# A change to a kernel

A Trainium2 kernel in raw Bass. Each change is traced through the code before it is run; then its result is given, and at the end why.

## The inputs

From the reference program:

~~~python
kernel_name = 'mk_gnn_preln_d1_gnn_r64_7ba095'
~~~

The reference program's inputs, by name, type and shape:

~~~text
x: float32 [100000, 64]
src: int32 [25000]
dst: int32 [25000]
edge_attr_64: float32 [25000, 64]
L0_gnn_W1_f: float32 [192, 128]
L0_gnn_b1_f: float32 [128]
L0_gnn_W2_f: float32 [128, 128]
L0_gnn_b2_f: float32 [128]
L0_gnn_W1_r: float32 [192, 128]
L0_gnn_b1_r: float32 [128]
L0_gnn_W2_r: float32 [128, 128]
L0_gnn_b2_r: float32 [128]
L0_gnn_Wn1: float32 [192, 128]
L0_gnn_bn1: float32 [128]
L0_gnn_Wn2: float32 [128, 64]
L0_gnn_bn2: float32 [64]
~~~

## The kernel

This version passes the check below.

~~~python
from contextlib import ExitStack
import concourse.bass as bass
from concourse import mybir
F32 = mybir.dt.float32
I32 = mybir.dt.int32
ALU = mybir.AluOpType
ACT = mybir.ActivationFunctionType
AX = mybir.AxisListType
P = 128
EPS = 1e-5
class Step:
    def __init__(self, count, n, base=0, unroll=1, turn=None):
        self.count, self.n, self.base, self.unroll, self.turn = count, n, base, unroll, turn
    def number(self, k=0):
        return self.n + k if self.turn is None else self.turn * self.unroll + (self.base + self.n + k)
    def least(self, k=0):
        return self.base + self.n + k
    def there(self, k=0):
        return self.turn is not None or 0 <= self.n + k < self.count
    def of(self, size, k=0):
        use, place = divmod(self.n + k, size)
        if self.turn is None:
            return use, place
        return self.turn * (self.unroll // size) + (self.base // size + use), place
    def do(self, stage, k=0, ring=2):
        if self.there(k):
            stage(*self.of(2, k), *(self.of(ring, k) if ring != 2 else ()))
def run(eng, count, loops, behind, body):
    done = 0
    for begin, end, unroll in loops:
        assert begin % unroll == 0 and end % unroll == 0
        for n in range(done, begin):
            body(Step(count, n))
        with eng.Fori(0, (end - begin) // unroll) as turn:
            turn = eng.snap(turn)
            for n in range(unroll):
                body(Step(count, n, begin, unroll, turn))
        done = end
    for n in range(done, count + behind):
        body(Step(count, n))
def gnn_layer(nc, x, src, dst, edge_attr, W1_f, b1_f, W2_f, b2_f, W1_r, b1_r, W2_r, b2_r, Wn1, bn1, Wn2, bn2, out):
    N, D = x.shape
    E = src.shape[0]
    M = W2_f.shape[1]
    assert D == 64 and M == P
    SRC, DST = 0, 1
    JT = 2
    KB = 2 * JT
    NT = -(-E // (P * JT)) * JT
    NB = NT // JT
    PAIRS = NB // 2
    TB = NT // 2
    TAIL = E - (NT - 1) * P
    RING = 4
    assert NB % 2 == 0 and 0 < TAIL < P and TB < P
    SPARE = N
    PAD = SPARE + KB * P
    ROWS = -(-(PAD + 2 * P) // P) * P
    ZC = (ROWS - N) * M // P
    G = 8
    WIN = G * P
    NW = -(-N // WIN)
    NRING = 4
    LASTP = (N - (NW - 1) * WIN) // G
    KEPT = NW // NRING
    MORE = 10
    MORE_FROM = KEPT - MORE
    assert NW % 2 == 0 and N % G == 0 and G * D == 2 * KB * D and 2 * KEPT <= PAIRS and 4 * KEPT <= NB
    table = nc.dram_tensor("table", (ROWS, M), F32, kind="Internal").ap()
    numbers = nc.dram_tensor("numbers", (2, NT * P), I32, kind="Internal").ap()
    behind_nodes = table[N:ROWS, :].rearrange("r m -> (r m)").rearrange("(p c) -> p c", p=P)
    with ExitStack() as ctx:
        def sb(name, shape, dt=F32):
            return ctx.enter_context(nc.sbuf_tensor(name, shape, dt))
        def sem(name):
            return ctx.enter_context(nc.semaphore(name))
        def sems(name):
            return [sem(f"{name}{s}") for s in range(2)]
        bank = [ctx.enter_context(nc.psum_tensor(f"bank{b}", [P, 512], F32)) for b in range(8)]
        ident = sb("ident", [P, P])
        earlier = sb("earlier", [P, KB * P])
        spare = sb("spare", [P, KB])
        eps = sb("eps", [P, 1])
        zeros = sb("zeros", [P, ZC])
        w1_ends = sb("w1_ends", [P, 2, M])
        w1_edge = sb("w1_edge", [D, 2, M])
        w2 = sb("w2", [P, 2, M])
        w2t = sb("w2t", [P, 2, M])
        w2n = sb("w2n", [P, 2, M])
        wn1_agg = sb("wn1_agg", [P, M])
        wn1_h = sb("wn1_h", [P, 2, M])
        wn2 = sb("wn2", [P, D])
        b1 = sb("b1", [P, 2])
        b2 = sb("b2", [P, 2])
        b2_wide = sb("b2_wide", [P, 2, P])
        b2n = sb("b2n", [P, KB, M])
        bn1_col = sb("bn1_col", [P, 1])
        bn2_col = sb("bn2_col", [P, 1])
        ends_int = sb("ends_int", [TB, 2, 2, P], I32)
        ends_row = sb("ends_row", [TB, 2, 2, P])
        ends_col = sb("ends_col", [P, NT, 2])
        def two(name, shape, dt=F32):
            return [sb(f"{name}{s}", [P] + shape, dt) for s in range(2)]
        edge_in = two("edge_in", [JT, D])
        others = two("others", [JT, 2, P], I32)
        ids = two("ids", [KB])
        gather_first = sb("gather_first", [P, NB * KB], I32)
        gather_at = [sb(f"gather_at{p}", [P, KB], I32) for p in range(RING)]
        got_even = sb("got_even", [P, PAIRS, KB * D])
        got_odd = [sb(f"got_odd{p}", [P, 1, KB * D]) for p in range(RING)]
        sums = two("sums", [KB])
        centred = two("centred", [KB, D])
        squares = two("squares", [KB, D])
        var = two("var", [KB])
        std = two("std", [KB])
        rstd = two("rstd", [KB])
        h_ends = two("h_ends", [KB, D])
        turned = two("turned", [JT * P])
        turned_edge = [sb(f"turned_edge{s}", [D, JT * P]) for s in range(2)]
        hidden = two("hidden", [2, JT * P])
        message = two("message", [KB, M])
        same = two("same", [KB, KB * P])
        junk = two("junk", [KB, KB * P], mybir.dt.bfloat16)
        before = two("before", [KB])
        to_spare = two("to_spare", [KB])
        moved = two("moved", [KB])
        scatter_at = two("scatter_at", [KB], I32)
        to_send = two("to_send", [KB, M])
        nx = [sb(f"nx{p}", [P, G, D]) for p in range(NRING)]
        ntab = [same[p // 2][:, :, :].rearrange("p a b -> p (a b)")[:, p % 2 * G * M:(p % 2 + 1) * G * M]
                for p in range(NRING)]
        all_sums = sb("all_sums", [P, NW, G])
        all_rstd = sb("all_rstd", [P, NW, G])
        ncentred = two("ncentred", [G, D])
        nsquares = two("nsquares", [G, D])
        nvar = two("nvar", [G])
        nstd = two("nstd", [G])
        nh = [sb(f"nh{p}", [P, G, D]) for p in range(NRING)]
        nxh = [sb(f"nxh{p}", [P, G, D]) for p in range(NRING - 1)]
        kept_more = sb("kept_more", [P, MORE, G * D])
        nturned = two("nturned", [G // 2 * P])
        nhidden = two("nhidden", [G * P])
        nout = two("nout", [G, D])
        s_params = sem("params_in")
        s_wn1h = sem("wn1_h_in")
        s_padded = sem("pad_numbers_written")
        s_ends = sem("ends_in")
        s_numbers = sem("numbers_stored")
        s_zeros = sem("zeros_made")
        s_table0 = sem("behind_nodes_zeroed")
        s_filled = sem("constants_filled")
        s_const = sem("constants_ready")
        s_rowf = sem("ends_as_float")
        s_b2wide = sem("b2_widened")
        s_setup_pe = sem("setup_products")
        s_setup_ev = sem("setup_copied")
        s_edge_in = sems("edge_in_")
        s_others = sems("others_in_")
        s_gat = [sem(f"gather_at_ready{p}") for p in range(RING)]
        s_got = [sem(f"rows_gathered{p}") for p in range(RING)]
        s_got_even = sem("even_rows_gathered")
        s_first = sem("gather_first_ready")
        s_sums = sems("sums_ready")
        s_centred = sems("centred_ready")
        s_squared = sems("squares_ready")
        s_var = sems("var_ready")
        s_std = sems("std_ready")
        s_rstd = sems("rstd_ready")
        s_h = sems("h_ends_ready")
        s_turn = sems("transposed")
        s_turned = sems("turned_ready")
        s_l1 = sems("layer1_done")
        s_hidden = sems("hidden_ready")
        s_l2 = sems("layer2_done")
        s_message = sems("message_ready")
        s_ids = sems("ids_ready")
        s_same = sems("same_ready")
        s_before = sems("before_counted")
        s_tospare = sems("to_spare_ready")
        s_moved = sems("moved_ready")
        s_sat = sems("scatter_at_ready")
        s_joined = sems("joined")
        s_send = sems("to_send_ready")
        s_added = sems("rows_added")
        s_gathers_begun = sem("gathers_begun")
        s_scatters_begun = sem("scatters_begun")
        b_x = [sem(f"b_x_in{p}") for p in range(NRING)]
        b_sums = sems("b_sums_ready")
        b_centred = sems("b_centred_ready")
        b_squared = sems("b_squares_ready")
        b_var = sems("b_var_ready")
        b_std = sems("b_std_ready")
        b_rstd = sems("b_rstd_ready")
        b_h = sems("b_h_ready")
        b_turn = sems("b_transposed")
        b_turned = sems("b_turned_ready")
        b_product = sems("b_product_done")
        b_rows = sems("b_rows_ready")
        b_stored = sems("b_rows_stored")
        e_means = sem("e_scaled_means_ready")
        e_x = [sem(f"e_x_in{p}") for p in range(NRING)]
        e_h = sems("e_h_ready")
        e_xh = sems("e_x_plus_h")
        e_stored = [sem(f"e_x_plus_h_stored{p}") for p in range(NRING - 1)]
        n_x = [sem(f"n_x_plus_h_in{p}") for p in range(NRING - 1)]
        n_tab = [sem(f"n_table_in{p}") for p in range(NRING)]
        n_turned = sems("n_table_transposed")
        n_hidden = sems("n_hidden_ready")
        n_l2 = sems("n_layer2_done")
        n_biased = sems("n_layer2_biased")
        n_back = sems("n_layer2_transposed")
        n_out = sems("n_out_ready")
        n_stored = sems("n_stored")
        N_PARAMS = 16
        block = ctx.enter_context(nc.Block())
        def first(i):
            return isinstance(i, int) and i == 0
        def in_ring(w, k):
            place = w.of(NRING, k)[1]
            return not (place == NRING - 1 or place == 1 and MORE_FROM <= w.least(k) // NRING < KEPT)
        def skipped(w, k):
            return MORE if w.of(NRING, k)[1] == 1 and w.least(k) // NRING >= KEPT else 0
        def kept_slot(w, k):
            turn, place = w.of(NRING, k)
            if place == 1:
                return kept_more[:, bass.ds(turn - MORE_FROM, 1), :].rearrange("p a (g d) -> p (a g) d", d=D)
            return got_even[:, bass.ds(2 * turn, 2), :].rearrange("p a (g d) -> p (a g) d", d=D)
        @block.sync
        def _(sp):
            def param(to, of):
                sp.dma_start(to, of).then_inc(s_params, 16)
            def set_up():
                for k in range(NRING):
                    Step(NW, 0).do(load_x_begin, k, ring=NRING)
                for half in range(2):
                    sp.dma_start(wn1_h[half * D:(half + 1) * D, half, :], Wn1[M:M + D, :]).then_inc(s_wn1h, 16)
                sp.wait_ge(s_padded, 2)
                full = TB * P
                rest = (TB - 1) * P
                for end, a in ((SRC, src), (DST, dst)):
                    sp.dma_start(ends_int[:, end, 0, :], a[0:full].rearrange("(t p) -> t p", p=P)).then_inc(s_ends, 16)
                    sp.dma_start(ends_int[0:TB - 1, end, 1, :],
                                 a[full:full + rest].rearrange("(t p) -> t p", p=P)).then_inc(s_ends, 16)
                    sp.dma_start(ends_int[TB - 1:TB, end, 1, 0:TAIL],
                                 a[full + rest:E].rearrange("(t p) -> t p", t=1)).then_inc(s_ends, 16)
                param(w2[:, 0, :], W2_r)
                param(w2[:, 1, :], W2_f)
                param(wn1_agg[:, :], Wn1[0:M, :])
                param(b2[:, 0:1], b2_r.rearrange("(p a) -> p a", a=1))
                param(b2[:, 1:2], b2_f.rearrange("(p a) -> p a", a=1))
                param(w1_ends[:, 1, :], W1_f[0:2 * D, :])
                param(w1_ends[0:D, 0, :], W1_r[D:2 * D, :])
                param(w1_ends[D:2 * D, 0, :], W1_r[0:D, :])
                param(w1_edge[:, 0, :], W1_r[2 * D:3 * D, :])
                param(w1_edge[:, 1, :], W1_f[2 * D:3 * D, :])
                param(b1[:, 0:1], b1_r.rearrange("(p a) -> p a", a=1))
                param(b1[:, 1:2], b1_f.rearrange("(p a) -> p a", a=1))
                param(wn2[:, :], Wn2)
                param(bn1_col[:, :], bn1.rearrange("(p a) -> p a", a=1))
                for k in range(NRING, 6):
                    Step(NW, 0).do(load_x_begin, k, ring=NRING)
                for half in range(2):
                    param(bn2_col[half * D:(half + 1) * D, :], bn2.rearrange("(p a) -> p a", a=1))
                sp.wait_ge(s_ends, 6 * 16)
                for end in (SRC, DST):
                    sp.dma_start(numbers[end, :].rearrange("(b t p) -> t b p", b=2, p=P),
                                 ends_int[:, end, :, :]).then_inc(s_numbers, 16)
            def load(i, s):
                last = isinstance(i, int) and i == PAIRS - 1 and s == 1
                first_edge = (2 * i + s) * (JT * P)
                if not first(i):
                    sp.wait_ge(s_turn[s], i)
                    sp.wait_ge(s_same[s], i)
                if last:
                    sp.dma_start(edge_in[s][:, 0, :],
                                 edge_attr[first_edge:first_edge + P, :]).then_inc(s_edge_in[s], 16)
                    sp.dma_start(edge_in[s][0:TAIL, 1, :], edge_attr[first_edge + P:E, :]).then_inc(s_edge_in[s], 16)
                else:
                    sp.dma_start(edge_in[s][:, :, :], edge_attr[bass.ds(first_edge, JT * P), :]
                                 .rearrange("(j p) d -> p j d", p=P)).then_inc(s_edge_in[s], 16)
                for end in (SRC, DST):
                    sp.dma_start(others[s][:, :, end, :],
                                 numbers[end:end + 1, bass.ds(first_edge, JT * P)]
                                 .rearrange("a (j p) -> a j p", p=P).to_broadcast([P, JT, P])
                                 ).then_inc(s_others[s], 16)
            def node_rows(a, i, s):
                return a[bass.ds((2 * i + s) * WIN, WIN), :].rearrange("(p g) d -> p (g d)", g=G)
            def is_last(i, s):
                return isinstance(i, int) and 2 * i + s == NW - 1
            def last_rows(a):
                return a[(NW - 1) * WIN:N, :].rearrange("(p g) d -> p (g d)", g=G)
            def load_window(a, i, s, to, landed):
                if is_last(i, s):
                    sp.dma_start(to[0:LASTP, :], last_rows(a)).then_inc(landed, 16)
                else:
                    sp.dma_start(to, node_rows(a, i, s)).then_inc(landed, 16)
            def store_window(a, i, s, of, stored):
                if is_last(i, s):
                    sp.dma_start(last_rows(a), of[0:LASTP, :]).then_inc(stored, 16)
                else:
                    sp.dma_start(node_rows(a, i, s), of).then_inc(stored, 16)
            def flat(a):
                return a[:, :, :].rearrange("p g d -> p (g d)")
            def load_x_begin(i, s, turn, place):
                if not first(turn):
                    sp.wait_ge(b_centred[s], i - 1)
                load_window(x, i, s, flat(nx[place]), b_x[place])
            def store_rows(i, s):
                sp.wait_ge(b_rows[s], 2 * (i + 1))
                store_window(table[0:N, :], i, s, nhidden[s][:, :], b_stored[s])
            def begin(w):
                w.do(load_x_begin, 6, ring=NRING)
                w.do(store_rows, -1)
                if w.least() == 3:
                    sp.wait_ge(s_numbers, 32)
                    load(0, 0)
                    load(0, 1)
                    sp.wait_ge(s_zeros, 1)
                    sp.dma_start(behind_nodes, zeros[:, :]).then_inc(s_table0, 16)
            set_up()
            run(sp, NW, [(4, 88, 4)], 1, begin)
            def load_x_edge(i, s, turn, place):
                if not first(turn):
                    sp.wait_ge(e_xh[s], i - 1)
                else:
                    sp.wait_ge(b_centred[s], NW // 2)
                load_window(x, i, s, flat(nx[place]), e_x[place])
            def store_xh(w, k):
                if not w.there(k) or not in_ring(w, k):
                    return
                i, s = w.of(2, k)
                sp.wait_ge(e_xh[s], i + 1)
                place = w.of(NRING, k)[1]
                store_window(out, i, s, flat(nxh[place]), e_stored[place])
            def batch(w):
                if w.least() >= 2:
                    w.do(load)
                w.do(load_x_edge, 2, ring=NRING)
                store_xh(w, -1)
            for k in range(2):
                Step(NW, 0).do(load_x_edge, k, ring=NRING)
            run(sp, NB, [(4, MORE_FROM * NRING, 4), (MORE_FROM * NRING, 92, 4)], 1, batch)
            def load_xh(w, k):
                if not w.there(k) or not in_ring(w, k):
                    return
                i, s = w.of(2, k)
                turn, place = w.of(NRING, k)
                if not first(turn):
                    sp.wait_ge(n_out[s], i - 1)
                load_window(out, i, s, flat(nx[place]), n_x[place])
            def load_table(i, s, turn, place):
                if not first(turn):
                    sp.wait_ge(n_turned[s], 2 * (i - 1))
                load_window(table[0:N, :], i, s, ntab[place], n_tab[place])
            def store(i, s):
                sp.wait_ge(n_out[s], i + 1)
                store_window(out, i, s, flat(nout[s]), n_stored[s])
            for place, turns in ((0, KEPT + 1), (1, KEPT + 1 - MORE), (2, KEPT)):
                sp.wait_ge(e_stored[place], 16 * turns)
            for s in range(2):
                sp.wait_ge(e_xh[s], NW // 2)
            for k in range(NRING):
                load_xh(Step(NW, 0), k)
            for s in range(2):
                sp.wait_ge(s_added[s], 16 * KB * PAIRS)
            for k in range(3):
                Step(NW, 0).do(load_table, k, ring=NRING)
            def window(w):
                w.do(load_table, 3, ring=NRING)
                w.do(store, -2)
                if w.least() >= 2:
                    load_xh(w, 2)
            split = (MORE_FROM - 1) * NRING
            run(sp, NW, [(4, split, NRING), (split, 92, NRING)], 2, window)
            for s in range(2):
                sp.wait_ge(n_stored[s], 16 * (NW // 2))
        @block.gpsimd
        def _(pool):
            for end in (SRC, DST):
                pool.iota(ends_int[:, end, :, :], pattern=[[0, 2], [1, P]], base=PAD + end * P,
                          channel_multiplier=0).then_inc(s_padded, 1)
            pool.iota(spare[:, :], pattern=[[P, KB]], base=SPARE, channel_multiplier=1,
                      allow_small_or_imprecise_dtypes=True).then_inc(s_const, 1)
            pool.memset(ident[:, :], 0.0).then_inc(s_filled, 1)
            pool.memset(earlier[:, :], 1.0).then_inc(s_filled, 1)
            pool.wait_ge(s_filled, 2)
            pool.affine_select(out=ident[:, :], in_=ident[:, :], compare_op=ALU.not_equal, fill=1.0, base=0,
                               pattern=[[-1, P]], channel_multiplier=1).then_inc(s_const, 1)
            tail = earlier[:, (KB - 1) * P:]
            pool.affine_select(out=tail, in_=tail, compare_op=ALU.is_gt, fill=0.0, base=0,
                               pattern=[[-1, P]], channel_multiplier=1).then_inc(s_const, 1)
            def gather(to, numbers, landed, tiles=range(KB)):
                for k in tiles:
                    pool.indirect_dma_start(to[:, k * D:(k + 1) * D], None, x,
                                            bass.IndirectOffsetOnAxis(ap=numbers[:, k:k + 1], axis=0)
                                            ).then_inc(landed, 16)
            def scatter(i, s):
                pool.wait_ge(s_sat[s], i + 1)
                pool.wait_ge(s_send[s], i + 1)
                if s == 1:
                    pool.wait_ge(s_added[0], 16 * KB * (i + 1))
                elif not first(i):
                    pool.wait_ge(s_added[1], 16 * KB * i)
                else:
                    pool.wait_ge(s_table0, 16)
                    for q in range(2):
                        pool.wait_ge(b_stored[q], 16 * (NW // 2))
                pool.sem_inc(s_scatters_begun, 1)
                for k in range(KB):
                    pool.indirect_dma_start(table, bass.IndirectOffsetOnAxis(ap=scatter_at[s][:, k:k + 1], axis=0),
                                            to_send[s][:, k, :], None, compute_op=ALU.add).then_inc(s_added[s], 16)
            def gather_odd(w):
                pair = w.of(2, 2 * RING)[0]
                turn, place = w.of(2 * RING, 2 * RING)
                place //= 2
                half = w.n % 2
                if half == 0:
                    pool.wait_ge(s_gat[place], turn)
                    pool.wait_ge(s_centred[1], pair - RING + 1)
                    pool.sem_inc(s_gathers_begun, 1)
                gather(got_odd[place][:, 0, :], gather_at[place], s_got[place],
                       range(half * JT, (half + 1) * JT))
            pool.wait_ge(s_first, 1)
            for i in range(PAIRS):
                if i < RING:
                    gather(got_odd[i][:, 0, :], gather_first[:, (2 * i + 1) * KB:(2 * i + 2) * KB], s_got[i])
                gather(got_even[:, i, :], gather_first[:, 2 * i * KB:(2 * i + 1) * KB], s_got_even)
            def batch(w):
                w.do(scatter)
                if w.there(2 * RING):
                    gather_odd(w)
            run(pool, NB, [(8, 88, 2 * RING)], 0, batch)
        @block.scalar
        def _(act):
            def square(i, s):
                act.wait_ge(s_centred[s], i + 1)
                if not first(i):
                    act.wait_ge(s_var[s], i)
                act.activation(squares[s][:, :, :], centred[s][:, :, :], ACT.Square,
                               scale=D ** -0.5).then_inc(s_squared[s], 1)
            def root(i, s):
                act.wait_ge(s_var[s], i + 1)
                act.activation(std[s][:, :], var[s][:, :], ACT.Sqrt, bias=eps[:, 0:1]).then_inc(s_std[s], 1)
            def copy_turned(i, s):
                act.wait_ge(s_turn[s], i + 1)
                if not first(i):
                    act.wait_ge(s_l1[s], i)
                act.copy(turned[s][:, :], bank[s][:, 0:JT * P]).then_inc(s_turned[s], 1)
                act.copy(turned_edge[s][:, :], bank[s][0:D, JT * P:2 * JT * P]).then_inc(s_turned[s], 1)
            def relu(i, s):
                act.wait_ge(s_l1[s], i + 1)
                if not first(i):
                    act.wait_ge(s_l2[s], i)
                for end in (SRC, DST):
                    act.activation(hidden[s][:, end, :], bank[2 + s][:, end * JT * P:(end + 1) * JT * P], ACT.Relu,
                                   bias=b1[:, end:end + 1]).then_inc(s_hidden[s], 1)
            def copy_sums(i, s):
                act.wait_ge(s_joined[s], i + 1)
                if not first(i):
                    act.wait_ge(s_added[s], 16 * KB * i)
                act.copy(to_send[s][:, :, :].rearrange("p k m -> p (k m)"), bank[6 + s][:, :]).then_inc(s_send[s], 1)
            def h_window(w, groups):
                if not w.there():
                    return
                i, s = w.of(2)
                turn, place = w.of(NRING)
                if groups[0] == 0:
                    act.wait_ge(e_x[place], 16 * (turn + 1))
                    if not first(i):
                        act.wait_ge(e_xh[s], i)
                at = bass.ds(w.number(), 1)
                for g in groups:
                    last = act.activation(nh[s][:, g, :], nx[place][:, g, :], ACT.Relu,
                                          bias=all_sums[:, at, g:g + 1].rearrange("p a g -> p (a g)"),
                                          scale=all_rstd[:, at, g:g + 1].rearrange("p a g -> p (a g)"))
                if groups[-1] == G - 1:
                    last.then_inc(e_h[s], 1)
            def batch(w):
                w.do(root)
                w.do(relu, -1)
                h_window(w, range(G // 2))
                w.do(square, 1)
                w.do(copy_sums, -2)
                w.do(copy_turned)
                h_window(w, range(G // 2, G))
            def square_begin(i, s):
                act.wait_ge(b_centred[s], i + 1)
                if not first(i):
                    act.wait_ge(b_var[s], i)
                act.activation(nsquares[s][:, :, :], ncentred[s][:, :, :], ACT.Square,
                               scale=D ** -0.5).then_inc(b_squared[s], 1)
            def root_begin(i, s):
                act.wait_ge(b_var[s], i + 1)
                act.activation(nstd[s][:, :], nvar[s][:, :], ACT.Sqrt, bias=eps[:, 0:1]).then_inc(b_std[s], 1)
            def copy_begin(i, s):
                act.wait_ge(b_turn[s], i + 1)
                if not first(i):
                    act.wait_ge(b_product[s], i)
                act.copy(nturned[s][:, :], bank[s][:, :]).then_inc(b_turned[s], 1)
            def copy_rows(half):
                def copy(i, s):
                    act.wait_ge(b_product[s], i + 1)
                    if not first(i):
                        act.wait_ge(b_stored[s], 16 * i)
                    act.copy(nhidden[s][:, half * 512:(half + 1) * 512], bank[2 + 2 * s + half][:, :]
                             ).then_inc(b_rows[s], 1)
                return copy
            def begin(w):
                w.do(root_begin, 2)
                w.do(square_begin, 3)
                w.do(copy_begin, 1)
                w.do(copy_rows(0), -1)
                w.do(copy_rows(1), -1)
            for k in range(3):
                Step(NW, 0).do(square_begin, k)
                if k < 2:
                    Step(NW, 0).do(root_begin, k)
                if k == 0:
                    copy_begin(0, 0)
            run(act, NW, [(4, 92, 4)], 1, begin)
            act.wait_ge(s_params, 16 * N_PARAMS)
            square(0, 0)
            act.wait_ge(e_means, 1)
            run(act, NB, [(4, 96, 4)], 2, batch)
            def relu_nodes(i, s):
                act.wait_ge(n_turned[s], 2 * (i + 1))
                if not first(i):
                    act.wait_ge(n_l2[s], i)
                for odd in range(2):
                    act.activation(nhidden[s][:, odd * 512:odd * 512 + 512], bank[2 + 2 * s + odd][:, :], ACT.Relu,
                                   bias=bn1_col[:, 0:1]).then_inc(n_hidden[s], 1)
            def add_bias(i, s):
                act.wait_ge(n_l2[s], i + 1)
                if not first(i):
                    act.wait_ge(n_back[s], i)
                act.activation(nturned[s][:, :], bank[s][:, :], ACT.Identity,
                               bias=bn2_col[:, 0:1]).then_inc(n_biased[s], 1)
            def window(w):
                w.do(relu_nodes)
                w.do(add_bias, -1)
            run(act, NW, [(4, 96, 4)], 1, window)
        @block.tensor
        def _(pe):
            pe.wait_ge(s_const, 6)
            pe.wait_ge(s_rowf, 1)
            for end in (SRC, DST):
                for b in range(2):
                    c = (2 * end + b) * TB
                    last = pe.transpose(bank[6][:, c:c + TB], ends_row[:, end, b, :], ident[0:TB, 0:TB])
            last.then_inc(s_setup_pe, 1)
            pe.wait_ge(s_wn1h, 32)
            def turn_weights():
                pe.wait_ge(s_params, 16 * N_PARAMS)
                for end in (SRC, DST):
                    last = pe.transpose(bank[7][:, end * M:(end + 1) * M], w2[:, end, :], ident[:, :])
                last.then_inc(s_setup_pe, 1)
            def weight_products():
                pe.wait_ge(s_setup_ev, 3)
                pe.wait_ge(s_b2wide, 2)
                for end in (SRC, DST):
                    pe.matmul(bank[6][:, end * M:(end + 1) * M], w2t[:, end, :], wn1_agg[:, :], start=True, stop=True)
                for end in (SRC, DST):
                    last = pe.matmul(bank[6][:, (2 + end) * M:(3 + end) * M], b2_wide[:, end, :], wn1_agg[:, :],
                                     start=True, stop=True)
                last.then_inc(s_setup_pe, 1)
            def turn_begin(i, s, turn, place):
                pe.wait_ge(b_h[s], i + 1)
                if not first(i):
                    pe.wait_ge(b_turned[s], i)
                for q in range(G // 2):
                    last = pe.transpose(bank[s][:, q * P:(q + 1) * P],
                                        nh[place][:, 2 * q:2 * q + 2, :].rearrange("p g d -> p (g d)"), ident[:, :])
                last.then_inc(b_turn[s], 1)
            def product(i, s):
                pe.wait_ge(b_turned[s], i + 1)
                if not first(i):
                    pe.wait_ge(b_rows[s], 2 * i)
                for q in range(G // 2):
                    half, c = divmod(q * 2 * M, 512)
                    last = pe.matmul(bank[2 + 2 * s + half][:, c:c + 2 * M], nturned[s][:, q * P:(q + 1) * P],
                                     wn1_h[:, :, :].rearrange("p a m -> p (a m)"), start=True, stop=True)
                last.then_inc(b_product[s], 1)
            def begin(w):
                w.do(turn_begin, 1, ring=NRING)
                w.do(product)
                if w.least() == 1:
                    turn_weights()
                if w.least() == 3:
                    weight_products()
            turn_begin(0, 0, 0, 0)
            run(pe, NW, [(4, 96, 4)], 0, begin)
            for s in range(2):
                pe.wait_ge(b_rows[s], NW)
                pe.wait_ge(b_turned[s], NW // 2)
            pe.wait_ge(s_setup_ev, 6)
            def turn(i, s):
                if not first(i):
                    pe.wait_ge(s_turned[s], 2 * i)
                if isinstance(i, int) and i == PAIRS - 1 and s == 1:
                    pe.wait_ge(s_edge_in[s], 16 * (i + 2))
                else:
                    pe.wait_ge(s_edge_in[s], 16 * (i + 1))
                pe.wait_ge(s_h[s], i + 1)
                for j in range(JT):
                    pe.transpose(bank[s][:, j * P:(j + 1) * P],
                                 h_ends[s][:, 2 * j:2 * j + 2, :].rearrange("p k d -> p (k d)"), ident[:, :])
                for j in range(JT):
                    last = pe.transpose(bank[s][0:D, (JT + j) * P:(JT + j + 1) * P], edge_in[s][:, j, :], ident[:, :])
                last.then_inc(s_turn[s], 1)
            def layer1(i, s):
                pe.wait_ge(s_turned[s], 2 * (i + 1))
                if not first(i):
                    pe.wait_ge(s_hidden[s], 2 * i)
                for end in (SRC, DST):
                    c = end * JT * P
                    pe.matmul(bank[2 + s][:, c:c + JT * P], w1_ends[:, end, :], turned[s][:, 0:JT * P],
                              start=True, stop=False)
                    last = pe.matmul(bank[2 + s][:, c:c + JT * P], w1_edge[:, end, :], turned_edge[s][:, :],
                                     start=False, stop=True)
                last.then_inc(s_l1[s], 1)
            def layer2(i, s):
                if not first(i):
                    pe.wait_ge(s_message[s], i)
                for end in (SRC, DST):
                    pe.wait_ge(s_hidden[s], 2 * i + 1 + end)
                    for j in range(JT):
                        k = 2 * j + end
                        last = pe.matmul(bank[4 + s][:, k * M:(k + 1) * M], hidden[s][:, end, j * P:(j + 1) * P],
                                         w2n[:, end, :], start=True, stop=True)
                last.then_inc(s_l2[s], 1)
            def join(i, s):
                pe.wait_ge(s_message[s], i + 1)
                pe.wait_ge(s_same[s], i + 1)
                if not first(i):
                    pe.wait_ge(s_send[s], i)
                for k in range(KB):
                    for o in range(k, KB):
                        last = pe.matmul(bank[6 + s][:, k * M:(k + 1) * M], same[s][:, o, k * P:(k + 1) * P],
                                         message[s][:, o, :], start=(o == k), stop=(o == KB - 1))
                last.then_inc(s_joined[s], 1)
            def batch(w):
                w.do(join, -2)
                w.do(turn)
                w.do(layer2, -1)
                w.do(layer1)
            run(pe, NB, [(4, 96, 2)], 2, batch)
            for s in range(2):
                pe.wait_ge(s_send[s], PAIRS)
                pe.wait_ge(s_message[s], PAIRS)
                pe.wait_ge(s_turned[s], 2 * PAIRS)
            def turn_table(i, s, turn, place):
                pe.wait_ge(n_tab[place], 16 * (turn + 1))
                if not first(i):
                    pe.wait_ge(n_hidden[s], 2 * i)
                for odd in range(2):
                    for q in range(G // 2):
                        g = 2 * q + odd
                        last = pe.transpose(bank[2 + 2 * s + odd][:, q * P:(q + 1) * P],
                                            ntab[place][:, g * M:(g + 1) * M], ident[:, :])
                    last.then_inc(n_turned[s], 1)
            def layer2_nodes(i, s):
                if not first(i):
                    pe.wait_ge(n_biased[s], i)
                pe.wait_ge(n_hidden[s], 2 * (i + 1))
                for c in range(0, 512, 256):
                    for odd in range(2):
                        last = pe.matmul(bank[s][odd * D:(odd + 1) * D, c:c + 256], wn2[:, :],
                                         nhidden[s][:, odd * 512 + c:odd * 512 + c + 256], start=True, stop=True)
                last.then_inc(n_l2[s], 1)
            def turn_back(i, s):
                pe.wait_ge(n_biased[s], i + 1)
                if not first(i):
                    pe.wait_ge(n_out[s], i)
                for q in range(G // 2):
                    last = pe.transpose(bank[6 + s][:, q * P:(q + 1) * P], nturned[s][:, q * P:(q + 1) * P], ident[:, :])
                last.then_inc(n_back[s], 1)
            def window(w):
                w.do(turn_table, ring=NRING)
                w.do(turn_back, -2)
                w.do(layer2_nodes, -1)
            run(pe, NW, [(4, 96, 4)], 2, window)
        @block.vector
        def _(dve):
            dve.memset(eps[:, :], EPS).then_inc(s_const, 1)
            dve.memset(wn1_h[0:D, 1, :], 0.0).then_inc(s_const, 1)
            dve.memset(wn1_h[D:2 * D, 0, :], 0.0).then_inc(s_const, 1)
            def edge_columns():
                dve.memset(zeros[:, :], 0.0).then_inc(s_zeros, 1)
                dve.wait_ge(s_ends, 6 * 16)
                dve.tensor_copy(ends_row[:, :, :, :], ends_int[:, :, :, :]).then_inc(s_rowf, 1)
                dve.wait_ge(s_setup_pe, 1)
                for end in (SRC, DST):
                    dve.tensor_copy(ends_col[:, :, end], bank[6][:, 2 * end * TB:(2 * end + 2) * TB]
                                    ).then_inc(s_setup_ev, 1)
                dve.wait_ge(s_setup_ev, 2)
                dve.tensor_scalar(gather_first[:, :], ends[:, 0:NB * KB], float(N - 1), None, ALU.min
                                  ).then_inc(s_first, 1)
            def copy_turned_weights():
                dve.wait_ge(s_params, 16 * N_PARAMS)
                for end in (SRC, DST):
                    dve.tensor_copy(b2_wide[:, end, :], b2[:, end:end + 1].to_broadcast([P, P])).then_inc(s_b2wide, 1)
                dve.wait_ge(s_setup_pe, 2)
                dve.tensor_copy(w2t[:, :, :].rearrange("p a m -> p (a m)"), bank[7][:, 0:2 * M]).then_inc(s_setup_ev, 1)
            def copy_weight_products():
                dve.wait_ge(s_setup_pe, 3)
                dve.tensor_copy(w2n[:, :, :].rearrange("p a m -> p (a m)"), bank[6][:, 0:2 * M]).then_inc(s_setup_ev, 1)
                for j in range(JT):
                    dve.tensor_copy(b2n[:, 2 * j:2 * j + 2, :].rearrange("p a m -> p (a m)"),
                                    bank[6][:, 2 * M:4 * M]).then_inc(s_setup_ev, 1)
            ends = ends_col[:, :, :].rearrange("p t e -> p (t e)")
            def gather_rows(w):
                place = w.of(2 * RING, 2 * RING)[1] // 2
                dve.tensor_copy(gather_at[place][:, :], gather_first[:, bass.ds(w.number(2 * RING + 1) * KB, KB)]
                                ).then_inc(s_gat[place], 1)
            def centre(w, k):
                i, s = w.of(2, k)
                if s == 0:
                    rows = got_even[:, bass.ds(i, 1), :]
                else:
                    turn, place = w.of(2 * RING, k)
                    rows = got_odd[place // 2][:, :, :]
                    dve.wait_ge(s_got[place // 2], 16 * KB * (turn + 1))
                rows = rows.rearrange("p a (k d) -> p (a k) d", d=D)
                if not first(i):
                    dve.wait_ge(s_h[s], i)
                dve.tensor_reduce(sums[s][:, :], rows, AX.X, ALU.add).then_inc(s_sums[s], 1)
                dve.wait_ge(s_sums[s], i + 1)
                dve.scalar_tensor_tensor(out=centred[s][:, :, :], in0=sums[s][:, :].to_broadcast([P, KB, D]),
                                         scalar=-1.0 / D, in1=rows, op0=ALU.mult, op1=ALU.add
                                         ).then_inc(s_centred[s], 1)
            def match(i, s):
                if not first(i):
                    dve.wait_ge(s_sat[s], i)
                dve.tensor_copy(ids[s][:, :], ends[:, bass.ds((2 * i + s) * KB, KB)]).then_inc(s_ids[s], 1)
                dve.wait_ge(s_ids[s], i + 1)
                dve.wait_ge(s_others[s], 32 * (i + 1))
                if not first(i):
                    dve.wait_ge(s_joined[s], i)
                row = others[s][:, :, :, :].rearrange("p j e q -> p (j e q)")
                for o in range(KB):
                    w = (o + 1) * P
                    last = dve.tensor_scalar(same[s][:, o, 0:w], row[:, 0:w], ids[s][:, o:o + 1], None, ALU.is_equal)
                last.then_inc(s_same[s], 1)
            def variance(i, s):
                dve.wait_ge(s_squared[s], i + 1)
                dve.tensor_reduce(var[s][:, :], squares[s][:, :, :], AX.X, ALU.add).then_inc(s_var[s], 1)
            def targets(i, s):
                dve.wait_ge(s_same[s], i + 1)
                for k in range(KB):
                    w = (k + 1) * P
                    last = dve.tensor_tensor_reduce(junk[s][:, k, 0:w], same[s][:, k, 0:w], earlier[:, KB * P - w:],
                                                    1.0, 0.0, ALU.mult, ALU.add, before[s][:, k:k + 1])
                last.then_inc(s_before[s], 1)
                dve.tensor_tensor(to_spare[s][:, :], spare[:, :], ids[s][:, :], ALU.subtract).then_inc(s_tospare[s], 1)
                dve.wait_ge(s_before[s], i + 1)
                dve.wait_ge(s_tospare[s], i + 1)
                dve.scalar_tensor_tensor(out=moved[s][:, :], in0=before[s][:, :], scalar=1.0, in1=to_spare[s][:, :],
                                         op0=ALU.min, op1=ALU.mult).then_inc(s_moved[s], 1)
            def aim(i, s):
                dve.wait_ge(s_moved[s], i + 1)
                if not first(i):
                    dve.wait_ge(s_added[s], 16 * KB * i)
                dve.tensor_tensor(scatter_at[s][:, :], moved[s][:, :], ids[s][:, :], ALU.add).then_inc(s_sat[s], 1)
            def messages(i, s):
                dve.wait_ge(s_l2[s], i + 1)
                if not first(i):
                    dve.wait_ge(s_joined[s], i)
                dve.tensor_tensor(message[s][:, :, :].rearrange("p k m -> p (k m)"), bank[4 + s][:, :],
                                  b2n[:, :, :].rearrange("p k m -> p (k m)"), ALU.add).then_inc(s_message[s], 1)
            def normal(i, s):
                dve.wait_ge(s_std[s], i + 1)
                dve.reciprocal(rstd[s][:, :], std[s][:, :]).then_inc(s_rstd[s], 1)
                dve.wait_ge(s_rstd[s], i + 1)
                if not first(i):
                    dve.wait_ge(s_turn[s], i)
                dve.scalar_tensor_tensor(out=h_ends[s][:, :, :], in0=centred[s][:, :, :], scalar=0.0,
                                         in1=rstd[s][:, :].to_broadcast([P, KB, D]), op0=ALU.max, op1=ALU.mult
                                         ).then_inc(s_h[s], 1)
            def batch(w):
                w.do(variance)
                w.do(aim, -2)
                if w.there(1):
                    centre(w, 1)
                w.do(match, -1)
                w.do(normal)
                if w.n % 2 == 0 and w.there(2 * RING):
                    gather_rows(w)
                w.do(targets, -1)
                w.do(messages, -1)
                add_h(w, -1)
            def add_h(w, k):
                if not w.there(k):
                    return
                i, s = w.of(2, k)
                turn, place = w.of(NRING, k)
                dve.wait_ge(e_h[s], i + 1)
                if not in_ring(w, k):
                    to = kept_slot(w, k)
                else:
                    to = nxh[place][:, :, :]
                    if not first(turn):
                        dve.wait_ge(e_stored[place], 16 * (turn - skipped(w, k)))
                dve.tensor_tensor(to, nx[place][:, :, :], nh[s][:, :, :], ALU.add).then_inc(e_xh[s], 1)
            def of_window(a, i, s):
                return a[:, bass.ds(2 * i + s, 1), :].rearrange("p a g -> p (a g)")
            def sum_begin(i, s, turn, place):
                dve.wait_ge(b_x[place], 16 * (turn + 1))
                dve.tensor_reduce(of_window(all_sums, i, s), nx[place][:, :, :], AX.X, ALU.add).then_inc(b_sums[s], 1)
            def centre_begin(i, s, turn, place):
                dve.wait_ge(b_sums[s], i + 1)
                if not first(i):
                    dve.wait_ge(b_h[s], i)
                of_all = of_window(all_sums, i, s)
                dve.scalar_tensor_tensor(out=ncentred[s][:, :, :], in0=of_all.to_broadcast([P, G, D]),
                                         scalar=-1.0 / D, in1=nx[place][:, :, :], op0=ALU.mult, op1=ALU.add
                                         ).then_inc(b_centred[s], 1)
            def variance_begin(i, s):
                dve.wait_ge(b_squared[s], i + 1)
                dve.tensor_reduce(nvar[s][:, :], nsquares[s][:, :, :], AX.X, ALU.add).then_inc(b_var[s], 1)
            def invert_begin(i, s):
                dve.wait_ge(b_std[s], i + 1)
                dve.reciprocal(of_window(all_rstd, i, s), nstd[s][:, :]).then_inc(b_rstd[s], 1)
            def normal_begin(i, s, turn, place):
                dve.wait_ge(b_rstd[s], i + 1)
                of_all = of_window(all_rstd, i, s)
                if not first(turn):
                    dve.wait_ge(b_turn[s], i - 1)
                dve.scalar_tensor_tensor(out=nh[place][:, :, :], in0=ncentred[s][:, :, :], scalar=0.0,
                                         in1=of_all.to_broadcast([P, G, D]), op0=ALU.max, op1=ALU.mult
                                         ).then_inc(b_h[s], 1)
            def begin(w):
                w.do(sum_begin, 3, ring=NRING)
                w.do(variance_begin, 2)
                w.do(centre_begin, 3, ring=NRING)
                w.do(invert_begin, 2)
                w.do(normal_begin, 2, ring=NRING)
                if w.least() == 2:
                    copy_turned_weights()
                if w.least() == 92:
                    copy_weight_products()
            for k in range(3):
                if k == 1:
                    edge_columns()
                Step(NW, 0).do(sum_begin, k, ring=NRING)
                Step(NW, 0).do(centre_begin, k, ring=NRING)
                if k < 2:
                    Step(NW, 0).do(variance_begin, k)
                    Step(NW, 0).do(invert_begin, k)
                    Step(NW, 0).do(normal_begin, k, ring=NRING)
            run(dve, NW, [(4, 92, 4)], 0, begin)
            dve.wait_ge(s_setup_ev, 6)
            dve.wait_ge(s_const, 6)
            dve.wait_ge(s_got_even, 16 * KB * PAIRS)
            for s in range(2):
                dve.wait_ge(b_rstd[s], NW // 2)
            dve.scalar_tensor_tensor(out=all_sums[:, :, :], in0=all_sums[:, :, :], scalar=-1.0 / D,
                                     in1=all_rstd[:, :, :], op0=ALU.mult, op1=ALU.mult).then_inc(e_means, 1)
            centre(Step(NB, 0), 0)
            run(dve, NB, [(8, MORE_FROM * NRING, 2 * RING), (MORE_FROM * NRING, 88, 2 * RING)], 2, batch)
            def output(w, k):
                if not w.there(k):
                    return
                i, s = w.of(2, k)
                turn, place = w.of(NRING, k)
                if in_ring(w, k):
                    dve.wait_ge(n_x[place], 16 * (turn + 1 - skipped(w, k)))
                    xh = nx[place][:, :, :]
                else:
                    xh = kept_slot(w, k)
                dve.wait_ge(n_back[s], i + 1)
                if not first(i):
                    dve.wait_ge(n_stored[s], 16 * i)
                dve.tensor_tensor(nout[s][:, :, :], bank[6 + s][:, :].rearrange("p (g d) -> p g d", d=D), xh, ALU.add
                                  ).then_inc(n_out[s], 1)
            run(dve, NW, [(4, MORE_FROM * NRING, NRING), (MORE_FROM * NRING, 96, NRING)], 2,
                lambda w: output(w, -2))
_INS = ['x', 'src', 'dst', 'edge_attr_64', 'L0_gnn_W1_f', 'L0_gnn_b1_f', 'L0_gnn_W2_f', 'L0_gnn_b2_f',
        'L0_gnn_W1_r', 'L0_gnn_b1_r', 'L0_gnn_W2_r', 'L0_gnn_b2_r', 'L0_gnn_Wn1', 'L0_gnn_bn1', 'L0_gnn_Wn2',
        'L0_gnn_bn2']
def kernel(**inputs):
    import numpy as _np
    import concourse.bacc as _bacc
    from concourse import mybir as _mybir
    from concourse.bass_utils import run_bass_kernel_spmd as _run
    nc = _bacc.Bacc("TRN2", target_bir_lowering=False, num_devices=1)
    arrays, args = {}, []
    for name in _INS:
        a = _np.ascontiguousarray(inputs[name])
        arrays[f"in_{name}"] = a
        args.append(nc.dram_tensor(f"in_{name}", a.shape, _mybir.dt.from_np(a.dtype), kind="ExternalInput").ap())
    out = nc.dram_tensor("out_x", inputs["x"].shape, _mybir.dt.float32, kind="ExternalOutput").ap()
    gnn_layer(nc, *args, out)
    r = _run(nc, [arrays], core_ids=[0])
    return r.results[0]["out_x"]
~~~

## The check

Each version is built for the chip and then run in the instruction-level simulator with its race detector on. The run must end, and the outputs must be finite and agree with the reference within bounds. A version can fail by a data race, a semaphore race, a deadlock, NaN or inf, wrong values, a read of memory that it has not written, or a refusal by the build. The simulator fills memory that was never written with NaN and refuses most reads of bytes that still belong to an earlier tile. The race detector takes semaphore waits and drains, with what follows from them, as order. Queue order serves between TensorE's matmuls and transposes, except in the row-tile case below; on another engine it does not order a compute instruction's write after an earlier compute instruction's read, whatever the distance. It also counts as data races, when nothing orders them, two engines on one PSUM bank and 32-partition quadrant, reads included; two matmuls from different row tiles of one tiling mode into one bank and quadrant; and two Pool instructions in which different Q7 cores both read or both write the same 16 partitions, the cores being counted from each operand's start partition. A wait on an engine's compute instruction covers its earlier compute instructions. Most reads of SBUF or PSUM bytes last written under another tensor's name are refused, padding included.

## Change 1, to the kernel above

~~~diff
--- before.py
+++ after.py
@@ -52,6 +52,7 @@
     TB = NT // 2
     TAIL = E - (NT - 1) * P
     RING = 4
+    FLIGHT = 3
     assert NB % 2 == 0 and 0 < TAIL < P and TB < P
     SPARE = N
     PAD = SPARE + KB * P
@@ -421,10 +422,16 @@
                 gather(got_odd[place][:, 0, :], gather_at[place], s_got[place],
                        range(half * JT, (half + 1) * JT))
             pool.wait_ge(s_first, 1)
+            begun = 0
             for i in range(PAIRS):
                 if i < RING:
                     gather(got_odd[i][:, 0, :], gather_first[:, (2 * i + 1) * KB:(2 * i + 2) * KB], s_got[i])
-                gather(got_even[:, i, :], gather_first[:, 2 * i * KB:(2 * i + 1) * KB], s_got_even)
+                for k in range(KB):
+                    if begun >= FLIGHT:
+                        pool.wait_ge(s_got_even, 16 * (begun - FLIGHT + 1))
+                        pool.sem_inc(s_gathers_begun, 1)
+                    gather(got_even[:, i, :], gather_first[:, 2 * i * KB:(2 * i + 1) * KB], s_got_even, [k])
+                    begun += 1
             def batch(w):
                 w.do(scatter)
                 if w.there(2 * RING):
~~~

### Trace

1. Hunk one adds the constant `FLIGHT = 3`, with no tensor. Hunk two, on the Pool queue, sets `begun = 0` and replaces the one call that issued four even gathers per pair with four single-tile calls. From the fourth call on, each is preceded by `pool.wait_ge(s_got_even, 16 * (begun - FLIGHT + 1))` and `pool.sem_inc(s_gathers_begun, 1)`. It touches `got_even`, `gather_first`, `s_got_even` and `s_gathers_begun`; shapes and allocations stay the same.

2. Do the single-tile calls still fill the same bytes? `gather(..., [k])` runs its own loop once and writes `got_even[:, i, k*D:(k+1)*D]` from index column `2*i*KB + k`. For i = 0 the columns are 0 to 3. For i = 20 they are 160 to 163. For the last pair they are `2*(PAIRS-1)*KB` plus 0 to 3. The calls name the same destinations and indices as before, each destination once. The bytes of `gather_first` are ordered by `pool.wait_ge(s_first, 1)` ahead of the loop. The operands are unchanged and legal.

3. Does the total of `s_got_even` still match the Vector wait? Each gather adds 16, there are KB = 4 per pair, and Vector waits for `16 * KB * PAIRS`. The sum is 64 * PAIRS, so that wait still needs every even gather and `got_even` is complete when read.

4. Can the throttle stop itself? At `begun = 3` the threshold is 16 and three gathers, worth 48, have been issued. At `begun = 4` it is 32 with 64 issued. At `begun = 100` it is 1568 with 1600 issued. At the last call, `begun = 4*PAIRS - 1`, it is 64*PAIRS - 48 with 64*PAIRS - 16 issued. The required amount is always 32 below what was issued, and those gathers depend on nothing later. The loop moves on, and Vector and Pool form no cycle here, since `s_first` is the only Vector signal it needs.

5. Does the extra `sem_inc` disturb a waiter? `s_gathers_begun` is incremented in this loop and in `gather_odd`, both on Pool, and no printed line waits on it. That closes it.

6. Which increments can satisfy the new wait? At `begun = 3`, gathers 0, 1 and 2 have been issued with no wait between them, all with `.then_inc(landed, 16)` on the single `s_got_even`. The wait asks for 16 out of a possible 48. The Trainium skill's DMA page says the count is made of separate increments from up to 16 engines that finish independently, and that two DMAs in flight on one semaphore let a wait pass before the earlier one has landed. Thus 16 can be gather 0 alone, or a mixture of early increments from gathers 0, 1 and 2. The value does not identify a gather.

7. Might the shared Pool queue put these increments in order? The same page states that DMAs through one engine or queue are not ordered in completion, and nothing orders them across the 16 engines. Issue order therefore does not supply the missing order. At `begun = 4`, threshold 32 can again be met from gathers 0 to 3, 64 possible; the middle trip has 1568 against 1600. At every throttled call the wait sits at a partial value with three gathers possibly outstanding.

8. Is such a partial wait used elsewhere in the printed code? `s_got[place]` is waited at `16 * KB * (turn + 1)`, and `gather_odd` refills that place only after `s_centred[1]`, so all its issued increments are needed. `s_added[s]` is waited at multiples of `16 * KB`, each batch complete before the next on that semaphore. `s_ends` needs all `6 * 16`, and `s_params` needs all `16 * N_PARAMS`, whose calls number 16. `e_stored` and `n_stored` have one store in flight per semaphore. The new wait is the only one that asks for fewer than all outstanding DMA increments.

9. Does the ambiguity also corrupt data? No instruction reads a gather's result on the strength of the throttle: the next gather writes separate columns, and the Vector read takes the full count. No data race or wrong values follow.

10. The fault is confined to the semaphore: from the fourth even gather on, a wait can be met by different increments, whatever the schedule. Space, operands, totals and progress hold. The forecast is a semaphore race on `s_got_even`; the remaining doubt is whether the detector treats increments of one Pool queue as ordered.

Verdict before the run: it fails with a semaphore race (chance of passing: 14 in 100).

### Result

The version failed with a semaphore race.

~~~text
SemaphoreRace: Pool (I-932) waits for semaphore $125 even_rows_gathered >= 16, which can be met by Pool (I-924) (incremented it to 16) and also by Pool (I-930) (incremented it to 48): on hardware the wait may pass after either.
~~~

## Trying a fix

Step 6 found it: the message's wait `even_rows_gathered >= 16` is the throttle at `begun = 3`; I-924 fits gather 0 and I-930 gather 2, reaching 48. Each of the `FLIGHT` slots needs its own semaphore, so every wait takes all its issued increments; Vector must await every slot.

~~~diff
--- before.py
+++ after.py
@@ -160,5 +160,5 @@
         s_gat = [sem(f"gather_at_ready{p}") for p in range(RING)]
         s_got = [sem(f"rows_gathered{p}") for p in range(RING)]
-        s_got_even = sem("even_rows_gathered")
+        s_got_even = [sem(f"even_rows_gathered{p}") for p in range(FLIGHT)]
         s_first = sem("gather_first_ready")
         s_sums = sems("sums_ready")
@@ -428,8 +428,9 @@
                     gather(got_odd[i][:, 0, :], gather_first[:, (2 * i + 1) * KB:(2 * i + 2) * KB], s_got[i])
                 for k in range(KB):
-                    if begun >= FLIGHT:
-                        pool.wait_ge(s_got_even, 16 * (begun - FLIGHT + 1))
+                    turn, place = divmod(begun, FLIGHT)
+                    if turn > 0:
+                        pool.wait_ge(s_got_even[place], 16 * turn)
                         pool.sem_inc(s_gathers_begun, 1)
-                    gather(got_even[:, i, :], gather_first[:, 2 * i * KB:(2 * i + 1) * KB], s_got_even, [k])
+                    gather(got_even[:, i, :], gather_first[:, 2 * i * KB:(2 * i + 1) * KB], s_got_even[place], [k])
                     begun += 1
             def batch(w):
@@ -858,5 +859,6 @@
             dve.wait_ge(s_setup_ev, 6)
             dve.wait_ge(s_const, 6)
-            dve.wait_ge(s_got_even, 16 * KB * PAIRS)
+            for place in range(FLIGHT):
+                dve.wait_ge(s_got_even[place], 16 * len(range(place, KB * PAIRS, FLIGHT)))
             for s in range(2):
                 dve.wait_ge(b_rstd[s], NW // 2)
~~~

Before call `begun`, its slot has received exactly `begun // FLIGHT` gathers, and the wait asks for all of them, so no other increment can meet it. At most three even gathers stay in flight. The three Vector counts add up to `16 * KB * PAIRS`, which still covers all of `got_even`. Two more semaphores are needed; about 136 are declared, well below 256, though the reserved ones leave a small doubt. A second fault hidden behind the first is unlikely. Chance of passing: 92 in 100.

The patched version passed the check.

The pass confirms that one semaphore per slot, with Vector's three totals, closes the semaphore race, and that 136 declared semaphores fit; the patched version was not run on a chip. The patch cures the fault and adds no order beyond the pacing that the change set out to give. It keeps `FLIGHT = 3` and gives up only two semaphores. The four edits were tested together.

## Why change 1 failed

The message names two increments of which either can meet the wait. For a wait for at least a count, an increment that the wait did not count is safe when it is ordered after the wait, or after the increments that the wait counted. Here gathers 1 and 2 are issued before the wait for 16, and nothing orders their increments after those of gather 0. The Trainium skill's DMA page supports this, since DMAs finish independently and one semaphore shared in flight lets a wait pass early. Before the change, the only wait on `s_got_even` was Vector's, for the full `16 * KB * PAIRS`, which needs every increment.

On a chip an early pass would only loosen the pacing. The gathers write separate columns, and Vector still takes the full total, so by the code no result is harmed (not run).

The trace in hindsight. The deciding steps that hold are 6 and 9.

Step 7 is false where it says "three gathers possibly outstanding" at every throttled call. At `begun = 4` four are issued, and the earlier wait for 16 may have been met by a mixture, so all four can be unfinished.

The recount upholds 1568 against 1600 at `begun = 100`, a shortfall of 32 at the last call, and 16 `s_params` loads.

The first result settles the doubt in step 10: queue order on Pool does not make the increments of these gathers ordered for the checker. The patched version passes with the same Pool queue and a semaphore for each slot.

To carry over. When a change throttles DMAs by waiting for part of the count of a semaphore that several in-flight DMAs share, check whether each increment that the threshold does not count is ordered after the wait, or after the increments that it counts. If one is ordered after neither, the wait names no particular DMA.
